# A change to a kernel

A Trainium2 kernel in raw Bass. Each change is traced through the code before it is run; then its result is given, and at the end why.

## The inputs

From the reference program:

~~~python
kernel_name = 'mk_xattn_ffn_d1_seqx_r4_2069c9'
~~~

The reference program's inputs, by name, type and shape:

~~~text
x: float32 [32, 128, 512]
ctx_2048: float32 [32, 128, 512]
L0_ffn_w_gate: float32 [2048, 512]
L0_ffn_w_up: float32 [2048, 512]
L0_ffn_w_down: float32 [512, 2048]
~~~

## The kernel

This version passes the check below. Parts that the changes do not touch are left out, as marked.

~~~python
from contextlib import ExitStack
import numpy as np
import concourse.bass as bass
from concourse import mybir
F32 = mybir.dt.float32
BF16 = mybir.dt.bfloat16
F16 = mybir.dt.float16
FP8 = mybir.dt.float8e4
I32 = mybir.dt.int32
ALU = mybir.AluOpType
ACT = mybir.ActivationFunctionType
AX = mybir.AxisListType.X
P = 128
TILES = 32
D = 512
HEADS = 16
HD = D // HEADS
I = 2048
EPS = 1e-5
MASKED = -10000.0
BLOCK = 32
NB = D // BLOCK
NK = D // P
CH = I // D
HG = 4
GROUPS = HEADS // HG
HV = HD + 1
HO = HEADS // 2
O_BANK = GROUPS - 2
KINDS = 3
EXP_FIELD = 0x7F800000
INV_BITS = float(250 << 23)
ACT_MAX = 7.5 / 64
W_MAX = 6.0 / 64
W_MIN_POW = 1.0 / 64
W_MAGIC = 1.5 * 2 ** 22
def blocks_last(ap):
    return ap.rearrange("p (j b) -> p j b", b=NB)
def build(nc, x, ctx_in, w_gate, w_up, w_down, identity, out):
# ... lines 40 to 42 left out
    with ExitStack() as whole:
        def tensors(stack):
            def sb(name, shape, dt):
                return stack.enter_context(nc.sbuf_tensor(name, shape, dt))
            def ps(name, shape, dt):
                return stack.enter_context(nc.psum_tensor(name, shape, dt))
            def sem(name):
                return stack.enter_context(nc.semaphore(name))
            return sb, ps, sem
        sb, ps, sem = tensors(whole)
        x1 = sb("x1", [P, TILES, D], F32)
# ... lines 54 to 63 left out
class Tile:
    def __init__(self, pair, parity):
        self.pair, self.parity = pair, parity
        self.n = pair * 2 + parity
    def back(self, lag):
        parity = (self.parity - lag) % 2
        return Tile(self.pair - (lag - self.parity + parity) // 2, parity)
def pipeline(eng, stages):
    last = max(lag for lag, _ in stages)
    peeled = last // 2 + 1
    def step(pair, parity, whole):
        for lag, stage in stages:
            tile = Tile(pair, parity).back(lag)
            if whole or 0 <= tile.n < TILES:
                stage(tile)
    for pair in range(peeled):
        step(pair, 0, False)
        step(pair, 1, False)
    with eng.Fori(peeled, TILES // 2) as pair:
        step(pair, 0, True)
        step(pair, 1, True)
    for t in range(TILES, TILES + last):
        step(t // 2, t % 2, False)
def at(lag, stage, *which):
    return lag, lambda tile: stage(tile, *which)
def wait(eng, sem, n):
    if isinstance(n, int) and n <= 0:
        return
    eng.wait_ge(sem, n)
def settled(eng, passed):
    eng.sem_inc(passed, 1)
def capped(n, top):
    return min(n, top) if isinstance(n, int) else n
def at_tile(buffer, tile):
    return buffer[:, tile.n, :]
def attention_phase(nc, tensors, x_rows, ctx_rows, w_gate, w_up, w_down, identity,
                    x1, hT, gateT, upT, downT, ident, identb, passed):
    with ExitStack() as stack:
        sb, ps, sem = tensors(stack)
# ... lines 103 to 111 left out
        minus_half = sb("minus_half", [P, 1], F32)
        qn = sb("qn", [P, D], F32)
        qT = sb("qT", [P, GROUPS, P], F32)
        kT = sb("kT", [P, GROUPS, HG, P], F32)
        probs = sb("probs", [P, 2, HEADS, P], F32)
        smax = sb("smax", [P, 2, HEADS], F32)
        p1T = sb("p1T", [P, 2, HG, P], F16)
        p2T = sb("p2T", [P, 2, HG, P], F16)
        rsum = sb("rsum", [P, 2, HO], F32)
        h = sb("h", [P, D], F32)
        attn = h[:, :].rearrange("p (o h e) -> p o h e", h=HO, e=HD)
        amax = sb("amax", [P, NB], F32)
        powr = sb("powr", [P, NB], I32)
        inv = sb("inv", [P, NB], I32)
        fac = sb("fac", [P, NB], BF16)
        z8 = sb("z8", [P, D], FP8)
        hq = sb("hq", [P, 2, D], BF16)
        wraw = sb("wraw", [P, KINDS, D], F32)
        wamax = sb("wamax", [P, KINDS * NB], F32)
        wpow = sb("wpow", [P, KINDS * NB], I32)
        winv = sb("winv", [P, KINDS * NB], I32)
        wfac = sb("wfac", [P, KINDS * NB], BF16)
        wy = sb("wy", [P, KINDS, D], F32)
        wM = sb("wM", [P, KINDS, D], BF16)
        wq = wM
# ... lines 137 to 147 left out
        w_in = sem("w_in")
# ... lines 149 to 156 left out
        turned = sem("turned")
# ... lines 158 to 169 left out
        q_steps = sem("q_steps")
        z_ready = sem("z_ready")
# ... lines 172 to 175 left out
        tw_free = sem("tw_free")
        ws_steps = sem("ws_steps")
        wy_ready = sem("wy_ready")
        wM_steps = sem("wM_steps")
        wr_steps = sem("wr_steps")
        wq_steps = sem("wq_steps")
        X1 = 3
        X1_O_READ = 2
        def wait_after(eng, sem, tile, back, n):
            if not (isinstance(tile.n, int) and tile.n < back):
                eng.wait_ge(sem, (tile.n - back) * GROUPS + n)
        def turn_q(tile):
            return tile.n * 2 + after_probs(tile.n - 2)
        def after_probs(n):
            return 0 if isinstance(n, int) and n < 0 else n * GROUPS
        def turn_p(tile, g):
            return capped((tile.n + 3) * 2, TILES * 2) + tile.n * GROUPS + g
        block = stack.enter_context(nc.Block())
        @block.sync
        def _(sp):
            gate_v = w_gate.rearrange("(m b r j) d -> m r j b d", m=CH, b=NB, r=NK)
            up_v = w_up.rearrange("(m b r j) d -> m r j b d", m=CH, b=NB, r=NK)
            down_v = w_down.rearrange("(o p) (m d) -> o m p d", p=P, d=D)
            sp.dma_start(ident[:, :], identity).then_inc(ident_in, 16)
            def load_x(tile):
                wait(sp, ln_steps, (tile.n - 1) * 3)
                settled(sp, passed)
                sp.dma_start(x1[:, tile.n, :], x_rows[bass.ds(tile.n * P, P), :]
                             ).then_inc(x_in[tile.parity], 16)
            def load_ctx(tile):
                u = tile.parity
                wait(sp, qk_copied, (tile.n - 1) * 2)
                settled(sp, passed)
                wait(sp, v3_ready, tile.n - 1)
                settled(sp, passed)
                sp.dma_start(ctx[:, u, :], ctx_rows[bass.ds(tile.n * P, P), :]
                             ).then_inc(ctx_in[u], 16)
            def load_weights(tile):
                if tile.parity:
                    return
                wait(sp, wM_steps, tile.pair * 2)
                settled(sp, passed)
                i = tile.pair
                if isinstance(i, int):
                    at = (slice(i // NK, i // NK + 1), slice(i % NK, i % NK + 1))
                else:
                    at = (bass.ds(i // NK, 1), bass.ds(i % NK, 1))
                for k, view in enumerate((gate_v, up_v)):
                    sp.dma_start(wraw[:, k, :],
                                 view[at].rearrange("m r j b d -> (m r j) b d")).then_inc(w_in, 16)
                sp.dma_start(wraw[:, 2, :], down_v[at].rearrange("o m p d -> (o m p) d")
                             ).then_inc(w_in, 16)
            pipeline(sp, [(0, load_x), (0, load_weights), (1, load_ctx)])
        @block.tensor
        def _(pe):
            pe.wait_ge(ident_in, 16)
            pe.wait_ge(identb_ready, 1)
            def turn_hidden(tile):
                pe.wait_ge(hq_steps, tile.n * 2 + 2)
                wait(pe, th_free, tile.n)
                for k in range(NK):
                    mm = nc.tensor.transpose(turnh[:, k * P:(k + 1) * P],
                                             hq[:, tile.parity, k * P:(k + 1) * P], identb[:, :])
                mm.then_inc(th_ready, 1)
            def turn_weights(tile, kind):
                if tile.parity:
                    return
                pe.wait_ge(wq_steps, tile.pair * 2 + 2)
                wait(pe, tw_free, tile.pair * KINDS + kind)
                for k in range(NK):
                    mm = nc.tensor.transpose(turnw[:, k * P:(k + 1) * P],
                                             wq[:, kind, k * P:(k + 1) * P], identb[:, :])
                mm.then_inc(tw_ready, 1)
            def turn_qk(tile):
                u = tile.parity
                pe.wait_ge(ln_steps, tile.n * 3 + 3)
                wait(pe, qk_copied, tile.n * 2 - 1)
                wait_after(pe, p2_ready, tile, 3, 3)
                for g in range(GROUPS):
                    mm = nc.tensor.transpose(turn[:, 0, g * P:(g + 1) * P],
                                             qn[:, g * P:(g + 1) * P], ident[:, :])
                mm.then_inc(turned, 1)
                pe.wait_ge(ctx_in[u], (tile.pair + 1) * 16)
                wait(pe, qk_copied, tile.n * 2)
                wait_after(pe, p2_ready, tile, 3, 4)
                for g in range(GROUPS):
                    mm = nc.tensor.transpose(turn[:, 1, g * P:(g + 1) * P],
                                             ctx[:, u, g * P:(g + 1) * P], ident[:, :])
                mm.then_inc(turned, 1)
            def score(tile, g):
                if g == 0:
                    pe.wait_ge(qk_copied, (tile.n + 1) * 2)
                wait_after(pe, s_copied, tile, 1, g + 1)
                if g == O_BANK and not (isinstance(tile.n, int) and tile.n < 2):
                    pe.wait_ge(x1_steps, (tile.n - 2) * X1 + X1_O_READ)
                mm = nc.tensor.matmul(banks[:, g, :], qT[:, g, :],
                                      kT[:, g, :, :].rearrange("p r k -> p (r k)"),
                                      start=True, stop=True)
                if g == GROUPS - 1:
                    mm.then_inc(s_ready, 1)
            def turn_probs(tile, g):
                pe.wait_ge(probs_ready, tile.n * HG + g + 1)
                if g < 2:
                    pe.wait_ge(qk_copied, capped((tile.n + 2) * 2 + g + 1, TILES * 2))
                else:
                    pe.wait_ge(p2_ready, tile.n * GROUPS + g - 1)
                for r in range(HG):
                    mm = nc.tensor.transpose(turn[:, g % 2, r * P:(r + 1) * P],
                                             probs[:, tile.parity, g * HG + r, :], ident[:, :])
                mm.then_inc(turned, 1)
            def weigh(tile, g):
                u = tile.parity
                if g == 0:
# ... lines 289 to 291 left out
                bank = O_BANK + (g * HG) // HO
                pe.wait_ge(s_copied, capped((tile.n + 1) * HG + bank + 1, TILES * HG))
                pe.wait_ge(p2_ready, tile.n * GROUPS + g + 1)
                for r in range(HG):
                    head = g * HG + r
                    cols = slice(head * HD, (head + 1) * HD)
                    o = outputs[:, head // HO, head % HO, :]
                    for part, p in enumerate((p1T, p2T)):
                        p = p[:, g % 2, r, :]
                        nc.tensor.matmul(o, p, v1[:, u, head, :], start=(part == 0), stop=False)
                        nc.tensor.matmul(o[:, 0:HD], p, v23[:, u, 0, cols],
                                         start=False, stop=False)
                        mm = nc.tensor.matmul(o[:, 0:HD], p, v23[:, u, 1, cols],
                                              start=False, stop=(part == 1))
                mm.then_inc(pv_done, 1)
            pipeline(pe, [at(4, turn_probs, 0), (5, turn_hidden), at(3, turn_weights, 0),
                          at(4, turn_probs, 1), at(2, score, 0), at(4, turn_probs, 2),
                          at(4, weigh, 0), at(3, turn_weights, 1), at(4, turn_probs, 3),
                          at(4, weigh, 1), at(2, score, 1), at(4, weigh, 2),
                          at(3, turn_weights, 2), at(4, weigh, 3), (1, turn_qk),
                          at(2, score, 2), at(2, score, 3)])
        @block.scalar
        def _(act):
            act.wait_ge(ident_in, 16)
            nc.scalar.activation(identb[:, :], ident[:, :], ACT.Copy).then_inc(identb_ready, 1)
            def copy_hidden(tile):
                act.wait_ge(th_ready, tile.n + 1)
                nc.scalar.activation(hT[:, tile.n, :], turnh, ACT.Copy).then_inc(th_free, 1)
            def copy_weights(tile, kind):
                if tile.parity:
                    return
                i = tile.pair
                act.wait_ge(tw_ready, i * KINDS + kind + 1)
                if kind < 2:
                    to = (gateT, upT)[kind][:, :, bass.ds(i * P, P)]
                else:
                    to = downT[:, bass.ds(i % NK * NK, NK), bass.ds(i // NK * P, P)]
                nc.scalar.activation(to, turnw.rearrange("p (k c) -> p k c", k=NK),
                                     ACT.Copy).then_inc(tw_free, 1)
            def copy_q(tile):
                wait(act, s_ready, tile.n)
                act.wait_ge(turned, turn_q(tile) + 1)
                nc.scalar.activation(qT[:, :, :].rearrange("p g c -> p (g c)"), turn[:, 0, :],
                                     ACT.Copy).then_inc(qk_copied, 1)
            def copy_k(tile):
                act.wait_ge(turned, turn_q(tile) + 2)
                if isinstance(tile.n, int) and tile.n == 0:
                    act.wait_ge(zeros_ready, 1)
                for r in range(HG):
                    rows = slice(r * HD, (r + 1) * HD)
                    last = nc.scalar.activation(kT[rows, :, r, :],
                                                turn[rows, 1, :].rearrange("p (g c) -> p g c", c=P),
                                                ACT.Copy)
                last.then_inc(qk_copied, 1)
            def copy_scores(tile, g):
                if g == 0:
                    wait(act, pv_done, (tile.n - 1) * GROUPS)
                    act.wait_ge(s_ready, tile.n + 1)
                nc.scalar.activation(probs[:, tile.parity, g * HG:(g + 1) * HG, :],
                                     s_ps[:, g, :, :], ACT.Copy).then_inc(s_copied, 1)
            def first_part(tile, g):
                act.wait_ge(turned, turn_p(tile, g) + 1)
                wait(act, pv_done, tile.n * GROUPS + g - 1)
                nc.scalar.activation(p1T[:, g % 2, :, :].rearrange("p r c -> p (r c)"),
                                     turn[:, g % 2, :], ACT.Copy).then_inc(p1_ready, 1)
            def split_values(tile):
                u = tile.parity
                act.wait_ge(ctx_in[u], (tile.pair + 1) * 16)
                wait(act, pv_done, (tile.n - 1) * GROUPS)
                nc.scalar.activation(v1[:, u, :, 0:HD],
                                     ctx[:, u, :].rearrange("p (h e) -> p h e", e=HD), ACT.Copy
                                     ).then_inc(v1_ready, 1)
            def split_values_again(tile):
                act.wait_ge(vrest_ready, tile.n + 1)
                nc.scalar.activation(v23[:, tile.parity, 0, :], ctx[:, tile.parity, :], ACT.Copy
                                     ).then_inc(v2_ready, 1)
            def exponentials(tile):
                u = tile.parity
                for g in range(HG):
                    act.wait_ge(smax_ready, tile.n * HG + g + 1)
                    for n in range(g * HG, (g + 1) * HG):
                        s = probs[:, u, n, :]
                        last = nc.scalar.activation(s, s, ACT.Exp, bias=smax[:, u, n:n + 1])
                    last.then_inc(probs_ready, 1)
            pipeline(act, [(2, copy_q), at(3, copy_scores, 0), at(4, first_part, 0),
                           (2, copy_k), at(4, first_part, 1), at(3, copy_scores, 1),
                           at(3, copy_scores, 2), at(3, copy_scores, 3),
                           (3, split_values_again), at(3, copy_weights, 0),
                           (5, copy_hidden), at(4, first_part, 2), at(3, copy_weights, 1),
                           at(4, first_part, 3), (3, exponentials),
                           at(3, copy_weights, 2), (2, split_values)])
        @block.gpsimd
        def _(pool):
            nc.gpsimd.memset(minus_half[:, :], -0.5).then_inc(half_ready, 1)
            nc.gpsimd.memset(v1[:, :, :, HD:HV], 1.0).then_inc(ones_ready, 1)
            nc.gpsimd.memset(kT[:, :, :, :], 0.0).then_inc(zeros_ready, 1)
            pool.wait_ge(half_ready, 1)
            def value_rest(tile):
                u = tile.parity
                pool.wait_ge(v1_ready, tile.n + 1)
                pool.wait_ge(qk_copied, (tile.n + 1) * 2)
                rest = ctx[:, u, :].rearrange("p (h e) -> p h e", e=HD)
                nc.gpsimd.tensor_tensor(rest, rest, v1[:, u, :, 0:HD], ALU.subtract
                                        ).then_inc(vrest_ready, 1)
            def third_part(tile):
                u = tile.parity
                pool.wait_ge(v2_ready, tile.n + 1)
                nc.gpsimd.tensor_tensor(v23[:, u, 1, :], ctx[:, u, :], v23[:, u, 0, :],
                                        ALU.subtract).then_inc(v3_ready, 1)
            def inverse_root(tile):
                u = tile.parity
                pool.wait_ge(ln_steps, tile.n * 3 + 2)
                settled(pool, passed)
                nc.gpsimd.tensor_scalar(rstd[:, u, 0:1], mv[:, u, 1:2], EPS, float(HD),
                                        ALU.add, ALU.mult).then_inc(rstd_steps, 1)
                pool.wait_ge(rstd_steps, tile.n * 2 + 1)
                settled(pool, passed)
                nc.gpsimd.tensor_tensor(rstd[:, u, 1:2], rstd[:, u, 0:1], minus_half[:, :],
                                        ALU.pow).then_inc(rstd_steps, 1)
            def inverse_root2(tile):
                u = tile.parity
                pool.wait_ge(ln2_steps, tile.n * 3 + 2)
                settled(pool, passed)
                nc.gpsimd.tensor_scalar(rstd2[:, u, 0:1], mv2[:, u, 1:2], EPS, None,
                                        ALU.add).then_inc(rstd2_steps, 1)
                pool.wait_ge(rstd2_steps, tile.n * 2 + 1)
                settled(pool, passed)
                nc.gpsimd.tensor_tensor(rstd2[:, u, 1:2], rstd2[:, u, 0:1], minus_half[:, :],
                                        ALU.pow).then_inc(rstd2_steps, 1)
            def mask(tile, g):
                pool.wait_ge(s_copied, tile.n * GROUPS + g + 1)
                settled(pool, passed)
                s = probs[:, tile.parity, g * HG:(g + 1) * HG, :]
                nc.gpsimd.affine_select(out=s, in_=s, compare_op=ALU.is_ge, fill=MASKED, base=0,
                                        pattern=[[0, HG], [-1, P]],
                                        channel_multiplier=1).then_inc(s_masked, 1)
            def round_hidden(tile):
                pool.wait_ge(q_steps, tile.n * 4 + 4)
                wait(pool, hq_steps, tile.n * 2 - 1)
                settled(pool, passed)
                nc.gpsimd.tensor_tensor(blocks_last(z8[:, :]), blocks_last(h[:, :]),
                                        inv[:, :].bitcast(F32).unsqueeze(1).to_broadcast([P, BLOCK, NB]),
                                        ALU.mult, saturate=False).then_inc(z_ready, 1)
            def normalise_weights(tile):
                if tile.parity:
                    return
                pool.wait_ge(ws_steps, tile.pair * 4 + 4)
                settled(pool, passed)
                for k in range(KINDS):
                    last = nc.gpsimd.tensor_tensor(
                        wy[:, k, :].rearrange("p (j b) -> p b j", b=NB),
                        wraw[:, k, :].rearrange("p (b j) -> p b j", b=NB),
                        winv[:, k * NB:(k + 1) * NB].bitcast(F32).unsqueeze(2).to_broadcast(
                            [P, NB, BLOCK]), ALU.mult)
                last.then_inc(wy_ready, 1)
            def round_weights(tile):
                if tile.parity:
                    return
                pool.wait_ge(wM_steps, tile.pair * 2 + 2)
                settled(pool, passed)
                nc.gpsimd.tensor_tensor(wy[:, :, :], wM[:, :, :], wy[:, :, :],
                                        ALU.subtract).then_inc(wr_steps, 1)
            def round_weights_back(tile):
                if tile.parity:
                    return
                pool.wait_ge(wr_steps, tile.pair * 2 + 1)
                settled(pool, passed)
                nc.gpsimd.tensor_tensor(wq[:, :, :], wM[:, :, :], wy[:, :, :],
                                        ALU.subtract).then_inc(wr_steps, 1)
            pipeline(pool, [(3, value_rest), at(3, mask, 0), at(3, mask, 1), at(3, mask, 2),
                            at(3, mask, 3), (3, third_part), (2, round_weights),
                            (2, round_weights_back), (1, normalise_weights),
                            (4, inverse_root2), (0, inverse_root), (4, round_hidden)])
        @block.vector
        def _(dve):
            def statistics(tile):
                dve.wait_ge(x_in[tile.parity], (tile.pair + 1) * 16)
                settled(dve, passed)
                nc.vector.bn_stats(stats[:, :], x1[:, tile.n, :]).then_inc(ln_steps, 1)
            def mean_and_variance(tile):
                dve.wait_ge(ln_steps, tile.n * 3 + 1)
                settled(dve, passed)
                nc.vector.bn_aggr(mv[:, tile.parity, :], stats[:, :]).then_inc(ln_steps, 1)
            def normalise(tile):
                u = tile.parity
                dve.wait_ge(rstd_steps, tile.n * 2 + 2)
                if not (isinstance(tile.n, int) and tile.n < 1):
                    dve.wait_ge(turned, turn_q(tile.back(1)) + 1)
                nc.vector.tensor_scalar(qn[:, :], x1[:, tile.n, :], mv[:, u, 0:1],
                                        rstd[:, u, 1:2], ALU.subtract, ALU.mult
                                        ).then_inc(ln_steps, 1)
            def second_part(tile, g):
                dve.wait_ge(p1_ready, tile.n * GROUPS + g + 1)
                nc.vector.tensor_tensor(p2T[:, g % 2, :, :].rearrange("p r c -> p (r c)"),
                                        turn[:, g % 2, :],
                                        p1T[:, g % 2, :, :].rearrange("p r c -> p (r c)"),
                                        ALU.subtract).then_inc(p2_ready, 1)
            def maxima(tile, g):
                u = tile.parity
                dve.wait_ge(s_masked, tile.n * GROUPS + g + 1)
                nc.vector.tensor_reduce(smax[:, u, g * HG:(g + 1) * HG],
                                        probs[:, u, g * HG:(g + 1) * HG, :], AX, ALU.max,
                                        negate=True).then_inc(smax_ready, 1)
            def reciprocals(tile):
                dve.wait_ge(pv_done, (tile.n + 1) * GROUPS)
                wait(dve, x1_steps, tile.n * X1)
                nc.vector.reciprocal(rsum[:, :, :], outputs[:, :, :, HD]).then_inc(x1_steps, 1)
            def weigh_outputs(tile):
                dve.wait_ge(x1_steps, tile.n * X1 + 1)
                wait(dve, z_ready, tile.n)
                nc.vector.tensor_tensor(attn, outputs[:, :, :, 0:HD],
                                        rsum[:, :, :].unsqueeze(3).to_broadcast([P, 2, HO, HD]),
                                        ALU.mult).then_inc(x1_steps, 1)
            def add_attention(tile):
                dve.wait_ge(x1_steps, tile.n * X1 + 2)
                nc.vector.tensor_tensor(x1[:, tile.n, :], x1[:, tile.n, :], h[:, :],
                                        ALU.add).then_inc(x1_steps, 1)
            def statistics2(tile):
                dve.wait_ge(x1_steps, tile.n * X1 + 3)
                settled(dve, passed)
                nc.vector.bn_stats(stats2[:, :], x1[:, tile.n, :]).then_inc(ln2_steps, 1)
            def mean_and_variance2(tile):
                dve.wait_ge(ln2_steps, tile.n * 3 + 1)
                settled(dve, passed)
                nc.vector.bn_aggr(mv2[:, tile.parity, :], stats2[:, :]).then_inc(ln2_steps, 1)
            def block_factors(values, a, pw, iv, f, sem, base):
                nc.vector.tensor_reduce(a, values, AX, ALU.max, apply_absolute_value=True
                                        ).then_inc(sem, 1)
                dve.wait_ge(sem, base + 1)
                nc.vector.tensor_scalar(pw, a.bitcast(I32), EXP_FIELD, None, ALU.bitwise_and
                                        ).then_inc(sem, 1)
                dve.wait_ge(sem, base + 2)
                nc.vector.tensor_scalar(iv, pw, -1.0, INV_BITS, ALU.mult, ALU.add).then_inc(sem, 1)
                nc.vector.tensor_scalar(f, pw.bitcast(F32), 16.0, None, ALU.mult).then_inc(sem, 1)
            def hidden(tile):
                u = tile.parity
                dve.wait_ge(rstd2_steps, tile.n * 2 + 2)
                wait(dve, z_ready, tile.n)
                nc.vector.tensor_scalar(h[:, :].rearrange("p (j b) -> p b j", b=NB),
                                        x1[:, tile.n, :].rearrange("p (b j) -> p b j", b=NB),
                                        mv2[:, u, 0:1], rstd2[:, u, 1:2], ALU.subtract, ALU.mult
                                        ).then_inc(ln2_steps, 1)
                dve.wait_ge(ln2_steps, tile.n * 3 + 3)
                wait(dve, hq_steps, tile.n * 2)
                block_factors(h[:, :].rearrange("p (j b) -> p b j", b=NB), amax[:, :], powr[:, :],
                              inv[:, :], fac[:, :], q_steps, tile.n * 4)
            def clamp_hidden(tile):
                u = tile.parity
                dve.wait_ge(z_ready, tile.n + 1)
                wait(dve, th_ready, tile.n - 1)
                settled(dve, passed)
                nc.vector.tensor_scalar(hq[:, u, :], z8[:, :], ACT_MAX, -ACT_MAX, ALU.min, ALU.max
                                        ).then_inc(hq_steps, 1)
            def scale_hidden(tile):
                u = tile.parity
                dve.wait_ge(hq_steps, tile.n * 2 + 1)
                nc.vector.tensor_tensor(blocks_last(hq[:, u, :]), blocks_last(hq[:, u, :]),
                                        fac[:, :].unsqueeze(1).to_broadcast([P, BLOCK, NB]),
                                        ALU.mult).then_inc(hq_steps, 1)
            def weight_factors(tile):
                if tile.parity:
                    return
                dve.wait_ge(w_in, (tile.pair + 1) * 16 * KINDS)
                wait(dve, wy_ready, tile.pair)
                wait(dve, wq_steps, tile.pair * 2)
                block_factors(wraw[:, :, :].rearrange("p k (b j) -> p (k b) j", j=BLOCK),
                              wamax[:, :], wpow[:, :], winv[:, :], wfac[:, :], ws_steps,
                              tile.pair * 4)
            def weight_powers(tile):
                if tile.parity:
                    return
                dve.wait_ge(wy_ready, tile.pair + 1)
                nc.vector.tensor_scalar(wraw[:, :, :].bitcast(I32), wy[:, :, :].bitcast(I32),
                                        EXP_FIELD, None, ALU.bitwise_and).then_inc(wM_steps, 1)
            def weight_magic(tile):
                if tile.parity:
                    return
                dve.wait_ge(wM_steps, tile.pair * 2 + 1)
                wait(dve, tw_ready, tile.pair * KINDS)
                nc.vector.tensor_scalar(wM[:, :, :], wraw[:, :, :], W_MIN_POW, W_MAGIC,
                                        ALU.max, ALU.mult).then_inc(wM_steps, 1)
            def finish_weights(tile):
                if tile.parity:
                    return
                dve.wait_ge(wr_steps, tile.pair * 2 + 2)
                nc.vector.tensor_scalar(wq[:, :, :], wq[:, :, :], W_MAX, -W_MAX,
                                        ALU.min, ALU.max).then_inc(wq_steps, 1)
                dve.wait_ge(wq_steps, tile.pair * 2 + 1)
                for k in range(KINDS):
                    w = wq[:, k, :].rearrange("p (j b) -> p j b", b=NB)
                    f = wfac[:, k * NB:(k + 1) * NB]
                    last = nc.vector.tensor_tensor(
                        w, w, f.unsqueeze(1).to_broadcast([P, BLOCK, NB]), ALU.mult)
                last.then_inc(wq_steps, 1)
            pipeline(dve, [at(4, second_part, 0), at(4, second_part, 1), at(3, maxima, 0),
                           at(4, second_part, 2), at(3, maxima, 1), at(4, second_part, 3),
                           at(3, maxima, 2), (4, reciprocals), at(3, maxima, 3),
                           (4, weigh_outputs), (0, statistics), (4, add_attention),
                           (0, mean_and_variance), (4, statistics2), (1, weight_powers),
                           (4, mean_and_variance2), (1, weight_magic), (0, normalise),
                           (2, finish_weights), (4, hidden), (0, weight_factors),
                           (4, clamp_hidden), (4, scale_hidden)])
def ffn_phase(nc, tensors, out_rows, x1, hT, gateT, upT, downT, identb, passed):
    with ExitStack() as stack:
        sb, ps, sem = tensors(stack)
        hTs = sb("hTs", [P, 2, NK, P], BF16)
        sg = sb("sg", [P, 2, D], F32)
        inter = sb("inter", [P, 2, D], F32)
        amax = sb("famax", [P, 2, NB], F32)
        powr = sb("fpowr", [P, 2, NB], I32)
        inv = sb("finv", [P, 2, NB], I32)
        fac = sb("ffac", [P, 2, NB], BF16)
        z8 = sb("fz8", [P, 2, D], FP8)
        zb = sb("fzb", [P, 2, D], BF16)
# ... lines 606 to 618 left out
        z_ready = sem("fz_ready")
# ... lines 620 to 626 left out
        def chunk(tile, m):
            return tile.n * CH + m
        @block.tensor
        def _(pe):
            def products(tile, m):
                c, s = chunk(tile, m), m % 2
                cols = slice(m * D, (m + 1) * D)
                if m == 0:
                    pe.wait_ge(h_ready, tile.n + 1)
                wait(pe, inter_ready, c - 1)
                for w, to in ((gateT, g_ps), (upT, u_ps)):
                    for k in range(NK):
                        mm = nc.tensor.matmul(to[:, s, :], hTs[:, tile.parity, k, :],
                                              w[:, k, cols], start=(k == 0), stop=(k == NK - 1))
                    mm.then_inc(gu_ready, 1)
            def turn_chunk(tile, m):
                c, s = chunk(tile, m), m % 2
                pe.wait_ge(iq_steps, c * 2 + 2)
                wait(pe, iT_ready, c - 1)
                for k in range(NK):
                    mm = nc.tensor.transpose(t_ps[:, s, k * P:(k + 1) * P],
                                             iq[:, s, k * P:(k + 1) * P], identb[:, :])
                mm.then_inc(t_ready, 1)
            def down(tile, m):
                if m == 0:
                    wait(pe, out_ready, tile.n - 1)
                pe.wait_ge(iT_ready, chunk(tile, m) + 1)
                for k in range(NK):
                    mm = nc.tensor.matmul(y_ps[:, tile.parity, :],
                                          iT[:, tile.parity, m, k * P:(k + 1) * P],
                                          downT[:, m * NK + k, :], start=(m == 0 and k == 0),
                                          stop=(m == CH - 1 and k == NK - 1))
                if m == CH - 1:
                    mm.then_inc(y_ready, 1)
            pipeline(pe, [(0, lambda t: products(t, 0)), (1, lambda t: turn_chunk(t, 2)),
                          (1, lambda t: down(t, 0)),
                          (0, lambda t: products(t, 1)), (1, lambda t: turn_chunk(t, 3)),
                          (1, lambda t: down(t, 1)),
                          (0, lambda t: products(t, 2)), (0, lambda t: turn_chunk(t, 0)),
                          (1, lambda t: down(t, 2)),
                          (0, lambda t: products(t, 3)), (0, lambda t: turn_chunk(t, 1)),
                          (1, lambda t: down(t, 3))])
        @block.scalar
        def _(act):
            def place_hidden(tile):
                wait(act, gu_ready, chunk(tile, 0) * 2 - CH * 2)
                nc.scalar.activation(hTs[:, tile.parity, :, :].rearrange("p k c -> p (k c)"),
                                     hT[:, tile.n, :], ACT.Copy).then_inc(h_ready, 1)
            def silu(tile, m):
                c, s = chunk(tile, m), m % 2
                act.wait_ge(gu_ready, c * 2 + 1)
                wait(act, inter_ready, c - 1)
                nc.scalar.activation(sg[:, s, :], g_ps[:, s, :], ACT.Silu).then_inc(silu_ready, 1)
            def factor(tile, m):
                c, s = chunk(tile, m), m % 2
                act.wait_ge(f_steps, c * 3 + 2)
                wait(act, iq_steps, c * 2 - 2)
                nc.scalar.activation(fac[:, s, :], powr[:, s, :].bitcast(F32), ACT.Copy,
                                     scale=16.0).then_inc(fac_ready, 1)
            def copy_chunk(tile, m):
                c, s = chunk(tile, m), m % 2
                act.wait_ge(t_ready, c + 1)
                if m == 0:
                    wait(act, y_ready, tile.n - 1)
                nc.scalar.activation(iT[:, tile.parity, m, :], t_ps[:, s, 0:D], ACT.Copy
                                     ).then_inc(iT_ready, 1)
            pipeline(act, [(0, place_hidden),
                           (1, lambda t: silu(t, 0)), (2, lambda t: copy_chunk(t, 2)),
                           (1, lambda t: factor(t, 0)),
                           (1, lambda t: silu(t, 1)), (2, lambda t: copy_chunk(t, 3)),
                           (1, lambda t: factor(t, 1)),
                           (1, lambda t: silu(t, 2)), (1, lambda t: copy_chunk(t, 0)),
                           (1, lambda t: factor(t, 2)),
                           (1, lambda t: silu(t, 3)), (1, lambda t: copy_chunk(t, 1)),
                           (1, lambda t: factor(t, 3))])
        @block.gpsimd
        def _(pool):
            def round_chunk(tile, m):
                c, s = chunk(tile, m), m % 2
                pool.wait_ge(f_steps, c * 3 + 3)
                wait(pool, iq_steps, c * 2 - 3)
                settled(pool, passed)
                nc.gpsimd.tensor_tensor(blocks_last(z8[:, s, :]), blocks_last(inter[:, s, :]),
                                        inv[:, s, :].bitcast(F32).unsqueeze(1).to_broadcast(
                                            [P, BLOCK, NB]), ALU.mult, saturate=False).then_inc(z_ready, 1)
            pipeline(pool, [(0, lambda t, m=m: round_chunk(t, m)) for m in range(CH)])
        @block.vector
        def _(dve):
            def multiply(tile, m):
                c, s = chunk(tile, m), m % 2
                dve.wait_ge(silu_ready, c + 1)
                dve.wait_ge(gu_ready, c * 2 + 2)
                wait(dve, z_ready, c - 1)
                nc.vector.tensor_tensor(inter[:, s, :], sg[:, s, :], u_ps[:, s, :], ALU.mult
                                        ).then_inc(inter_ready, 1)
                dve.wait_ge(inter_ready, c + 1)
                base = c * 3
                wait(dve, fac_ready, c - 1)
                a, pw = amax[:, s, :], powr[:, s, :]
                nc.vector.tensor_reduce(a, inter[:, s, :].rearrange("p (j b) -> p b j", b=NB), AX,
                                        ALU.max, apply_absolute_value=True).then_inc(f_steps, 1)
                dve.wait_ge(f_steps, base + 1)
                nc.vector.tensor_scalar(pw, a.bitcast(I32), EXP_FIELD, None, ALU.bitwise_and
                                        ).then_inc(f_steps, 1)
                dve.wait_ge(f_steps, base + 2)
                nc.vector.tensor_scalar(inv[:, s, :], pw, -1.0, INV_BITS, ALU.mult, ALU.add
                                        ).then_inc(f_steps, 1)
            def finish_chunk(tile, m):
                c, s = chunk(tile, m), m % 2
                dve.wait_ge(z_ready, c + 1)
                settled(dve, passed)
                nc.vector.tensor_scalar(zb[:, s, :], z8[:, s, :], ACT_MAX, -ACT_MAX,
                                        ALU.min, ALU.max).then_inc(iq_steps, 1)
                dve.wait_ge(iq_steps, c * 2 + 1)
                dve.wait_ge(fac_ready, c + 1)
                wait(dve, t_ready, c - 1)
                nc.vector.tensor_tensor(blocks_last(iq[:, s, :]), blocks_last(zb[:, s, :]),
                                        fac[:, s, :].unsqueeze(1).to_broadcast([P, BLOCK, NB]),
                                        ALU.mult).then_inc(iq_steps, 1)
            def add_up(tile):
                u = tile.parity
                dve.wait_ge(y_ready, tile.n + 1)
                wait(dve, out_done[u], tile.pair * 16)
                nc.vector.tensor_tensor(y[:, u, :], y_ps[:, u, :], x1[:, tile.n, :], ALU.add
                                        ).then_inc(out_ready, 1)
            pipeline(dve, [(0, lambda t: multiply(t, 0)), (1, lambda t: finish_chunk(t, 3)),
                           (0, lambda t: multiply(t, 1)), (0, lambda t: finish_chunk(t, 0)),
                           (0, lambda t: multiply(t, 2)), (0, lambda t: finish_chunk(t, 1)),
                           (0, lambda t: multiply(t, 3)), (0, lambda t: finish_chunk(t, 2)),
                           (1, add_up)])
        @block.sync
        def _(sp):
            def store(tile):
                u = tile.parity
                sp.wait_ge(out_ready, tile.n + 1)
                settled(sp, passed)
                sp.dma_start(out_rows[bass.ds(tile.n * P, P), :], y[:, u, :]
                             ).then_inc(out_done[u], 16)
            pipeline(sp, [(0, store)])
            for u in range(2):
                sp.wait_ge(out_done[u], 16 * TILES // 2)
def kernel(x, ctx_2048, L0_ffn_w_gate, L0_ffn_w_up, L0_ffn_w_down):
    import concourse.bacc as bacc
# ... lines 770 to 772 left out
    for name, a in (("x", x), ("ctx", ctx_2048), ("w_gate", L0_ffn_w_gate), ("w_up", L0_ffn_w_up),
# ... lines 774 to 776 left out
        args.append(nc.dram_tensor(f"{name}_dram", a.shape, mybir.dt.from_np(a.dtype),
                                   kind="ExternalInput").ap())
    args.append(nc.dram_tensor("out_dram", (TILES, P, D), F32, kind="ExternalOutput").ap())
# ... lines 780 to 783 left out
~~~

## The check

Each version is built for the chip and then run in the instruction-level simulator with its race detector on. The run must end, and the outputs must be finite and agree with the reference within bounds. A version can fail by a data race, a semaphore race, a deadlock, NaN or inf, wrong values, a read of memory that it has not written, or a refusal by the build. The simulator fills memory that was never written with NaN and refuses most reads of bytes that still belong to an earlier tile. The race detector takes semaphore waits and drains, with what follows from them, as order. Queue order serves between TensorE's matmuls and transposes, except in the row-tile case below; on another engine it does not order a compute instruction's write after an earlier compute instruction's read, whatever the distance. It also counts as data races, when nothing orders them, two engines on one PSUM bank and 32-partition quadrant, reads included; two matmuls from different row tiles of one tiling mode into one bank and quadrant; and two Pool instructions in which different Q7 cores both read or both write the same 16 partitions, the cores being counted from each operand's start partition. A wait on an engine's compute instruction covers its earlier compute instructions. Most reads of SBUF or PSUM bytes last written under another tensor's name are refused, padding included.

## Change 1, to the kernel above

~~~diff
--- before.py
+++ after.py
@@ -119,7 +119,7 @@
         p2T = sb("p2T", [P, 2, HG, P], F16)
         rsum = sb("rsum", [P, 2, HO], F32)
         h = sb("h", [P, D], F32)
-        attn = h[:, :].rearrange("p (o h e) -> p o h e", h=HO, e=HD)
+        attn = qn[:, :].rearrange("p (o h e) -> p o h e", h=HO, e=HD)
         amax = sb("amax", [P, NB], F32)
         powr = sb("powr", [P, NB], I32)
         inv = sb("inv", [P, NB], I32)
@@ -184,11 +184,11 @@
         def wait_after(eng, sem, tile, back, n):
             if not (isinstance(tile.n, int) and tile.n < back):
                 eng.wait_ge(sem, (tile.n - back) * GROUPS + n)
-        def turn_q(tile):
+        def q_place(tile):
             return tile.n * 2 + after_probs(tile.n - 2)
         def after_probs(n):
             return 0 if isinstance(n, int) and n < 0 else n * GROUPS
-        def turn_p(tile, g):
+        def probs_place(tile, g):
             return capped((tile.n + 3) * 2, TILES * 2) + tile.n * GROUPS + g
         block = stack.enter_context(nc.Block())
         @block.sync
@@ -246,8 +246,7 @@
                     mm = nc.tensor.transpose(turnw[:, k * P:(k + 1) * P],
                                              wq[:, kind, k * P:(k + 1) * P], identb[:, :])
                 mm.then_inc(tw_ready, 1)
-            def turn_qk(tile):
-                u = tile.parity
+            def turn_q(tile):
                 pe.wait_ge(ln_steps, tile.n * 3 + 3)
                 wait(pe, qk_copied, tile.n * 2 - 1)
                 wait_after(pe, p2_ready, tile, 3, 3)
@@ -255,6 +254,8 @@
                     mm = nc.tensor.transpose(turn[:, 0, g * P:(g + 1) * P],
                                              qn[:, g * P:(g + 1) * P], ident[:, :])
                 mm.then_inc(turned, 1)
+            def turn_k(tile):
+                u = tile.parity
                 pe.wait_ge(ctx_in[u], (tile.pair + 1) * 16)
                 wait(pe, qk_copied, tile.n * 2)
                 wait_after(pe, p2_ready, tile, 3, 4)
@@ -304,12 +305,12 @@
                         mm = nc.tensor.matmul(o[:, 0:HD], p, v23[:, u, 1, cols],
                                               start=False, stop=(part == 1))
                 mm.then_inc(pv_done, 1)
-            pipeline(pe, [at(4, turn_probs, 0), (5, turn_hidden), at(3, turn_weights, 0),
-                          at(4, turn_probs, 1), at(2, score, 0), at(4, turn_probs, 2),
-                          at(4, weigh, 0), at(3, turn_weights, 1), at(4, turn_probs, 3),
-                          at(4, weigh, 1), at(2, score, 1), at(4, weigh, 2),
-                          at(3, turn_weights, 2), at(4, weigh, 3), (1, turn_qk),
-                          at(2, score, 2), at(2, score, 3)])
+            pipeline(pe, [at(4, turn_probs, 0), at(4, turn_probs, 1), at(2, score, 0),
+                          at(4, turn_probs, 2), at(4, weigh, 0), (6, turn_hidden),
+                          at(4, turn_probs, 3), at(4, weigh, 1), at(2, score, 1),
+                          at(3, turn_weights, 0), at(4, weigh, 2), (1, turn_q),
+                          at(3, turn_weights, 1), at(4, weigh, 3), (1, turn_k),
+                          at(3, turn_weights, 2), at(2, score, 2), at(2, score, 3)])
         @block.scalar
         def _(act):
             act.wait_ge(ident_in, 16)
@@ -330,11 +331,11 @@
                                      ACT.Copy).then_inc(tw_free, 1)
             def copy_q(tile):
                 wait(act, s_ready, tile.n)
-                act.wait_ge(turned, turn_q(tile) + 1)
+                act.wait_ge(turned, q_place(tile) + 1)
                 nc.scalar.activation(qT[:, :, :].rearrange("p g c -> p (g c)"), turn[:, 0, :],
                                      ACT.Copy).then_inc(qk_copied, 1)
             def copy_k(tile):
-                act.wait_ge(turned, turn_q(tile) + 2)
+                act.wait_ge(turned, q_place(tile) + 2)
                 if isinstance(tile.n, int) and tile.n == 0:
                     act.wait_ge(zeros_ready, 1)
                 for r in range(HG):
@@ -350,7 +351,7 @@
                 nc.scalar.activation(probs[:, tile.parity, g * HG:(g + 1) * HG, :],
                                      s_ps[:, g, :, :], ACT.Copy).then_inc(s_copied, 1)
             def first_part(tile, g):
-                act.wait_ge(turned, turn_p(tile, g) + 1)
+                act.wait_ge(turned, probs_place(tile, g) + 1)
                 wait(act, pv_done, tile.n * GROUPS + g - 1)
                 nc.scalar.activation(p1T[:, g % 2, :, :].rearrange("p r c -> p (r c)"),
                                      turn[:, g % 2, :], ACT.Copy).then_inc(p1_ready, 1)
@@ -376,9 +377,9 @@
             pipeline(act, [(2, copy_q), at(3, copy_scores, 0), at(4, first_part, 0),
                            (2, copy_k), at(4, first_part, 1), at(3, copy_scores, 1),
                            at(3, copy_scores, 2), at(3, copy_scores, 3),
-                           (3, split_values_again), at(3, copy_weights, 0),
-                           (5, copy_hidden), at(4, first_part, 2), at(3, copy_weights, 1),
-                           at(4, first_part, 3), (3, exponentials),
+                           at(4, first_part, 2), (3, split_values_again), (6, copy_hidden),
+                           at(4, first_part, 3), at(3, copy_weights, 0),
+                           at(3, copy_weights, 1), (3, exponentials),
                            at(3, copy_weights, 2), (2, split_values)])
         @block.gpsimd
         def _(pool):
@@ -459,9 +460,9 @@
                 nc.gpsimd.tensor_tensor(wq[:, :, :], wM[:, :, :], wy[:, :, :],
                                         ALU.subtract).then_inc(wr_steps, 1)
             pipeline(pool, [(3, value_rest), at(3, mask, 0), at(3, mask, 1), at(3, mask, 2),
-                            at(3, mask, 3), (3, third_part), (2, round_weights),
-                            (2, round_weights_back), (1, normalise_weights),
-                            (4, inverse_root2), (0, inverse_root), (4, round_hidden)])
+                            at(3, mask, 3), (3, third_part), (1, normalise_weights),
+                            (2, round_weights), (5, round_hidden), (2, round_weights_back),
+                            (0, inverse_root), (4, inverse_root2)])
         @block.vector
         def _(dve):
             def statistics(tile):
@@ -476,7 +477,7 @@
                 u = tile.parity
                 dve.wait_ge(rstd_steps, tile.n * 2 + 2)
                 if not (isinstance(tile.n, int) and tile.n < 1):
-                    dve.wait_ge(turned, turn_q(tile.back(1)) + 1)
+                    dve.wait_ge(turned, q_place(tile.back(1)) + 1)
                 nc.vector.tensor_scalar(qn[:, :], x1[:, tile.n, :], mv[:, u, 0:1],
                                         rstd[:, u, 1:2], ALU.subtract, ALU.mult
                                         ).then_inc(ln_steps, 1)
@@ -498,13 +499,13 @@
                 nc.vector.reciprocal(rsum[:, :, :], outputs[:, :, :, HD]).then_inc(x1_steps, 1)
             def weigh_outputs(tile):
                 dve.wait_ge(x1_steps, tile.n * X1 + 1)
-                wait(dve, z_ready, tile.n)
+                dve.wait_ge(turned, capped(probs_place(tile, GROUPS) + 1, TILES * (2 + GROUPS)))
                 nc.vector.tensor_tensor(attn, outputs[:, :, :, 0:HD],
                                         rsum[:, :, :].unsqueeze(3).to_broadcast([P, 2, HO, HD]),
                                         ALU.mult).then_inc(x1_steps, 1)
             def add_attention(tile):
                 dve.wait_ge(x1_steps, tile.n * X1 + 2)
-                nc.vector.tensor_tensor(x1[:, tile.n, :], x1[:, tile.n, :], h[:, :],
+                nc.vector.tensor_tensor(x1[:, tile.n, :], x1[:, tile.n, :], qn[:, :],
                                         ALU.add).then_inc(x1_steps, 1)
             def statistics2(tile):
                 dve.wait_ge(x1_steps, tile.n * X1 + 3)
@@ -514,9 +515,7 @@
                 dve.wait_ge(ln2_steps, tile.n * 3 + 1)
                 settled(dve, passed)
                 nc.vector.bn_aggr(mv2[:, tile.parity, :], stats2[:, :]).then_inc(ln2_steps, 1)
-            def block_factors(values, a, pw, iv, f, sem, base):
-                nc.vector.tensor_reduce(a, values, AX, ALU.max, apply_absolute_value=True
-                                        ).then_inc(sem, 1)
+            def powers(a, pw, iv, f, sem, base):
                 dve.wait_ge(sem, base + 1)
                 nc.vector.tensor_scalar(pw, a.bitcast(I32), EXP_FIELD, None, ALU.bitwise_and
                                         ).then_inc(sem, 1)
@@ -531,10 +530,14 @@
                                         x1[:, tile.n, :].rearrange("p (b j) -> p b j", b=NB),
                                         mv2[:, u, 0:1], rstd2[:, u, 1:2], ALU.subtract, ALU.mult
                                         ).then_inc(ln2_steps, 1)
+            def hidden_maxima(tile):
                 dve.wait_ge(ln2_steps, tile.n * 3 + 3)
+                nc.vector.tensor_reduce(amax[:, :], h[:, :].rearrange("p (j b) -> p b j", b=NB),
+                                        AX, ALU.max, apply_absolute_value=True
+                                        ).then_inc(q_steps, 1)
+            def hidden_powers(tile):
                 wait(dve, hq_steps, tile.n * 2)
-                block_factors(h[:, :].rearrange("p (j b) -> p b j", b=NB), amax[:, :], powr[:, :],
-                              inv[:, :], fac[:, :], q_steps, tile.n * 4)
+                powers(amax[:, :], powr[:, :], inv[:, :], fac[:, :], q_steps, tile.n * 4)
             def clamp_hidden(tile):
                 u = tile.parity
                 dve.wait_ge(z_ready, tile.n + 1)
@@ -548,16 +551,21 @@
                 nc.vector.tensor_tensor(blocks_last(hq[:, u, :]), blocks_last(hq[:, u, :]),
                                         fac[:, :].unsqueeze(1).to_broadcast([P, BLOCK, NB]),
                                         ALU.mult).then_inc(hq_steps, 1)
+            def weight_maxima(tile):
+                if tile.parity:
+                    return
+                dve.wait_ge(w_in, (tile.pair + 1) * 16 * KINDS)
+                nc.vector.tensor_reduce(wamax[:, :],
+                                        wraw[:, :, :].rearrange("p k (b j) -> p (k b) j", j=BLOCK),
+                                        AX, ALU.max, apply_absolute_value=True
+                                        ).then_inc(ws_steps, 1)
             def weight_factors(tile):
                 if tile.parity:
                     return
-                dve.wait_ge(w_in, (tile.pair + 1) * 16 * KINDS)
                 wait(dve, wy_ready, tile.pair)
                 wait(dve, wq_steps, tile.pair * 2)
-                block_factors(wraw[:, :, :].rearrange("p k (b j) -> p (k b) j", j=BLOCK),
-                              wamax[:, :], wpow[:, :], winv[:, :], wfac[:, :], ws_steps,
-                              tile.pair * 4)
-            def weight_powers(tile):
+                powers(wamax[:, :], wpow[:, :], winv[:, :], wfac[:, :], ws_steps, tile.pair * 4)
+            def element_powers(tile):
                 if tile.parity:
                     return
                 dve.wait_ge(wy_ready, tile.pair + 1)
@@ -583,14 +591,15 @@
                     last = nc.vector.tensor_tensor(
                         w, w, f.unsqueeze(1).to_broadcast([P, BLOCK, NB]), ALU.mult)
                 last.then_inc(wq_steps, 1)
-            pipeline(dve, [at(4, second_part, 0), at(4, second_part, 1), at(3, maxima, 0),
-                           at(4, second_part, 2), at(3, maxima, 1), at(4, second_part, 3),
-                           at(3, maxima, 2), (4, reciprocals), at(3, maxima, 3),
-                           (4, weigh_outputs), (0, statistics), (4, add_attention),
-                           (0, mean_and_variance), (4, statistics2), (1, weight_powers),
-                           (4, mean_and_variance2), (1, weight_magic), (0, normalise),
-                           (2, finish_weights), (4, hidden), (0, weight_factors),
-                           (4, clamp_hidden), (4, scale_hidden)])
+            pipeline(dve, [at(4, second_part, 0), (1, normalise), at(4, second_part, 1),
+                           at(3, maxima, 0), at(4, second_part, 2), at(3, maxima, 1),
+                           at(4, second_part, 3), at(3, maxima, 2), at(3, maxima, 3),
+                           (4, reciprocals), (5, hidden), (4, weigh_outputs),
+                           (5, hidden_maxima), (4, add_attention), (5, hidden_powers),
+                           (0, statistics), (4, statistics2), (0, mean_and_variance),
+                           (0, weight_maxima), (1, element_powers),
+                           (4, mean_and_variance2), (5, clamp_hidden), (1, weight_magic),
+                           (5, scale_hidden), (2, finish_weights), (0, weight_factors)])
 def ffn_phase(nc, tensors, out_rows, x1, hT, gateT, upT, downT, identb, passed):
     with ExitStack() as stack:
         sb, ps, sem = tensors(stack)
~~~

### Trace

1. The hunks, in order.
- `attn` becomes a view of `qn` instead of `h`.
- The helper `turn_q` becomes `q_place`, and `turn_p` becomes `probs_place`; the callers follow.
- PE: `turn_qk` splits into `turn_q` (bank `turn[:,0]`, reads `qn`) and `turn_k` (`turn[:,1]`, reads `ctx`). The pipeline is reordered and `turn_hidden` goes from lag 5 to 6.
- ACT: reordered, `copy_hidden` at lag 6.
- Pool: reordered, `round_hidden` at lag 5.
- DVE: `weigh_outputs` drops the wait on `z_ready` and gains one on `turned`; `add_attention` reads `qn`; `block_factors` splits into maxima and `powers`; `normalise` goes to lag 1, `hidden` and its followers to lag 5; `weight_powers` is renamed `element_powers`.

2. New use of `qn`: which accesses must be ordered? In iteration t, DVE writes it in `normalise` (tile t-1), PE reads it in `turn_q` (t-1), DVE writes it in `weigh_outputs` (t-4) and reads it in `add_attention` (t-4). The next `normalise` (tile t) overwrites it.
- `add_attention` before the next `normalise`: queue order alone does not serve. `statistics2` has `dve.wait_ge(x1_steps, tile.n * X1 + 3)`, met only by `add_attention`, and it precedes the next `normalise`. Ordered.
- `turn_q` before `weigh_outputs`: the new `turned` wait is meant for this, so its number needs counting.

3. Count `turned` on PE. Each iteration t adds four from `turn_probs` (t-4), then one from `turn_q` (t-1) and one from `turn_k` (t-1). Before `turn_q` (t-1) the count is 2(t-1) + 4(t-3). The wait for tile n = t-4 is `probs_place(tile, GROUPS) + 1` = 2(n+3) + 4n + 4 + 1.
- First trip, t=4, n=0: wait 11. Tiles 0 to 2 gave 6, probabilities of tile 0 gave 4, `turn_q` of tile 3 makes 11. Right.
- Middle, t=16, n=12: wait 30 + 48 + 5 = 83; before `turn_q` (15) the count is 30 + 52 = 82. Right.
- t=32, n=28: wait 62 + 112 + 5 = 179; 62 + 116 = 178, and `turn_q` (31) makes 179. Right.
So `qn` is safe while a `turn_q` exists in that iteration.

4. What happens at t=33, where `turn_q` of tile 32 is not issued? The tail passes Python integers, so `capped` acts. For n=29 the inner cap gives min(64, 64) = 64, so the wait is 64 + 116 + 4 + 1 = 185. The outer cap is `TILES * (2 + GROUPS)` = 192 and does not reduce it.
After the four `turn_probs` of tile 29 the count is 64 + 30*4 = 184. The 185th increment is `turn_probs` (30, 0), in PE iteration 34. Lateness alone need not be fatal; does PE get there?

5. PE at t=33 still has `score` for tile 31 (lag 2), whose groups 2 and 3 close the iteration. `O_BANK = GROUPS - 2` is 2, and group 2 executes `pe.wait_ge(x1_steps, (tile.n - 2) * X1 + X1_O_READ)`: (31-2)*3 + 2 = 89.
Incrementers of `x1_steps` are `reciprocals`, `weigh_outputs` and `add_attention`, three per tile. Tiles 0 to 28 give 87, `reciprocals` (29) gives 88, and the 89th is `weigh_outputs` (29).
That instruction sits behind `turned` >= 185. PE cannot issue `turn_probs` (30, 0) before its own stream passes `score` (31, 2). DVE cannot skip its wait either. No other printed line increments `turned`. This is a closed cycle, independent of timing.

6. Is an earlier fault met first? Check the other moved pieces.
`normalise` at lag 1: `ln_steps` still runs statistics, mean, normalise per tile, since `normalise` (t-1) precedes `statistics` (t). Does `statistics` (t) overwrite `stats` while `mean_and_variance` (t-1) reads it? `normalise` waits on `rstd_steps`, whose producer waited on `ln_steps` at n*3+2. Closed. `mv` and `rstd` alternate by parity, and the reuse passes `ln_steps` waits for the later tile.

7. `hidden` at lag 5: `ln2_steps` counts stay in order, because `hidden` (t-5) precedes `statistics2` (t-4). `stats2` is freed through `rstd2_steps`. Overwriting `h` waits `z_ready` >= n, so the previous `round_hidden` has read it, and that had waited for `q_steps` at +4, after the maxima.
`amax` is overwritten after the previous `powers` waited for base+2. `powr`, `inv` and `fac` follow `hq_steps` at n*2, whose completion covers earlier DVE work; `z_ready` frees `inv`. `hq` of parity u waits `th_ready` >= n-1, so `turn_hidden` (n-2) is done. `z8` is held by `hq_steps` at n*2-1.

8. Weights: the maxima wait on `w_in`; the loads wait on `wM_steps` at pair*2, after `weight_magic` read `wraw`. `weight_factors` follows `finish_weights`, which waits on `wr_steps` at 2p+2, so the next `normalise_weights` overwrites `wy` after its last reader. `wamax` and `wpow` are freed by the `ws_steps` and `wq_steps` waits.

9. PE split: `turn_q` keeps the `qk_copied` and `p2_ready` waits for bank 0, `turn_k` keeps those for bank 1. ACT's reordered waits reach only work that PE issues without needing the moved ACT instructions. The Pool order has `round_weights` (t-2) before `round_hidden` (t-5); its `weight_magic` ran in the previous DVE iteration, so no cycle arises there. The PSUM declarations and the first lines of `weigh` are left out; nothing is assumed of them.

10. Weighing: the steady-state moves hold on the printed lines. The certain fault is in the drain: DVE waits for `turned` 185 in `weigh_outputs` (29), PE waits for `x1_steps` 89 in `score` (31, 2), and each owes the other its increment. The forecast is a deadlock near the end of the attention phase.

Verdict before the run: it deadlocks (chance of passing: 3 in 100).

### Result

The version deadlocked.

~~~text
DeadlockException: Deadlock detected!
simulate(): machine quiescent with 17 timeline(s) still parked — deadlock:
  Core 0: PE waits for DVE, DVE waits for PE.
  The program has branches, so an instruction said to be still to come may never run.
  Core 0: PE is stuck at I-1728 (Matmult, kernel.py:272): x1_steps (Sem127) is 88 and must be >= 89. DVE I-3819 (TensorTensor, kernel.py:503) would add 1, but DVE is stuck at it; 7 more instructions would add to it.
  Core 0: DVE is stuck at I-3819 (TensorTensor, kernel.py:503): turned (Sem117) is 184 and must be >= 185. PE I-1736 (Matmult, kernel.py:284) would add 1, but comes 6 instructions after I-1728, where PE is stuck; 7 more instructions would add to it.
  Core 0: SP is stuck at I-3957 (EventSemaphore, just before kernel.py:772): barrier_Pool_Activation_PE_DVE_SP_release (Sem97) is 0 and must be >= 1. P
~~~

## Trying a fix

Steps 4 and 5 found this fault: DVE I-3819 is `weigh_outputs` (29), with `turned` at 184 of 185; PE I-1728 is `score` (31, 2), with `x1_steps` at 88 of 89. The cap must drop the absent `turn_q` increment before the probabilities' counts are added.

~~~diff
--- before.py
+++ after.py
@@ -500,5 +500,6 @@
             def weigh_outputs(tile):
                 dve.wait_ge(x1_steps, tile.n * X1 + 1)
-                dve.wait_ge(turned, capped(probs_place(tile, GROUPS) + 1, TILES * (2 + GROUPS)))
+                dve.wait_ge(turned, capped((tile.n + 3) * 2 + 1, TILES * 2)
+                            + (tile.n + 1) * GROUPS)
                 nc.vector.tensor_tensor(attn, outputs[:, :, :, 0:HD],
                                         rsum[:, :, :].unsqueeze(3).to_broadcast([P, 2, HO, HD]),
~~~

Tiles 0 to 28 keep their numbers, 179 for tile 28. Tiles 29, 30 and 31 now wait for 184, 188 and 192, which PE reaches before the waiting `score` or with its last `turn_probs`. All three counts include `turn_q` (31), so `qn` stays protected. The risk is a race or a fault in the longer drain of `hidden` and `turn_hidden` that the deadlock hid; the printed waits show none, so a pass is likely. Chance of passing: 88 in 100.

The patched version passed the check.

The run confirms that attention drains and the phase after it ends without a race or wrong values; the patched version was not run on a chip. The patch cures the fault and gives up nothing: no move is undone, and the last three tiles still wait for every read of `qn`. The `+ 1` in `first_part` needs no such mending, since it counts a `turn_probs` that every tile has.

## Why change 1 failed

The rule is that a wait's target must be met by increments that do not themselves need the waiting instruction. In this code, the `+ 1` in `weigh_outputs` stands for a `turn_q`, and only `TILES` of those exist, so it belongs under the same cap as the other q and k increments.

Before the change `attn` was a view of `h`, so `weigh_outputs` did not touch `qn` and had no wait on `turned`; its `wait(dve, z_ready, tile.n)` counted Pool work on earlier tiles only.

The code makes the cycle, and the Trainium skill's TensorE page says matmuls start in program order, so a chip would hang too (not run).

The trace in hindsight. The forecast was right. Step 5 decided it, on the count in step 4, and both hold. One sentence in step 9 is too broad: the moved `copy_weights` for kind 1 waits on `turn_weights` of kind 1, which PE holds on `tw_free` until the moved `copy_weights` for kind 0 is done. No cycle follows, because ACT issues kind 0 first. The result settles the doubt at the end of step 4, whether PE gets to `turn_probs` (30, 0): it does not. The patched version keeps the other moves in steps 6 to 9, and with them it passes this check. No second fault was named, and the verdict rested on no left-out line.

To carry over. When a wait counts increments from several software-pipelined stages on one semaphore, work out its target for the drain iterations, where one stage has ended; a one added for that stage belongs inside that stage's own cap.
